# A change to a kernel

A Trainium2 kernel in raw Bass for eight cores. Each change is traced through the code before it is run; then its result is given, and at the end why.

## The inputs

From the reference program:

~~~python
kernel_name = 'mk_conv_preact_d2_conv_nchw1024_ae31a1'
~~~

The reference program's inputs, by name, type and shape, before any split over the cores:

~~~text
x: float32 [128, 1024, 14, 14]
L1_conv_w1: float32 [256, 1024, 1, 1]
L1_conv_w2: float32 [256, 256, 3, 3]
L1_conv_w3: float32 [1024, 256, 1, 1]
L1_conv_g1: float32 [256]
L1_conv_b1: float32 [256]
L1_conv_m1: float32 [256]
L1_conv_v1: float32 [256]
L1_conv_g2: float32 [256]
L1_conv_b2: float32 [256]
L1_conv_m2: float32 [256]
L1_conv_v2: float32 [256]
L1_conv_g3: float32 [1024]
L1_conv_b3: float32 [1024]
L1_conv_m3: float32 [1024]
L1_conv_v3: float32 [1024]
~~~

## The kernel

This version passes the check below. Parts that the changes do not touch are left out, as marked.

~~~python
from contextlib import ExitStack
import concourse.bass as bass
from concourse import mybir
F32 = mybir.dt.float32
F32R = mybir.dt.float32r
ALU = mybir.AluOpType
ACT = mybir.ActivationFunctionType
CORES = 8
P = 128
SIDE = 14
S = SIDE * SIDE
C = 1024
CJ = C // P
MID = 256
# ... lines 15 to 20 stand in the diff
ROW = 2 * SIDE
WARM_UPS = 12, 10
GROUP_PARTS = 4
GN_EPS = 1e-5
BN_EPS = 1e-5
W1, W2, W3 = CJ * MID, MC * TAPS * MID, MC * C
# ... lines 27 to 32 stand in the diff
    pairs = samples // 2
    x_rows = x.rearrange("n (p j) h w -> n p (j h w)", j=CJ)
    out_pairs = out.rearrange("(q s) (p j) h w -> q p s (j h w)", s=2, j=CJ)
    with ExitStack() as ctx:
        def sb(name, shape, dt=F32):
            return ctx.enter_context(nc.sbuf_tensor(name, shape, dt))
        def sem(name):
            return ctx.enter_context(nc.semaphore(name))
        x_ring = sb("x_ring", [P, SLOTS, 2, CJ, S])
        fa = sb("fa", [P, CJ, 2, S], F32R)
# ... lines 43 to 53 stand in the diff
        minus_half_eye = sb("minus_half_eye", [P, P])
        m0 = sb("m0", [P, 2])
        m1 = sb("m1", [S1, 2])
        sq0 = sb("sq0", [P, 2])
# ... lines 58 to 76 left out
        scale = [sb(f"scale{n}", [P, SLOTS, 2]) for n in range(2)]
# ... lines 78 to 83 left out
        bn_scale = sb("bn_scale", [P, BN_COLS])
        bn_shift = sb("bn_shift", [P, BN_COLS])
        conv_ps = [ctx.enter_context(nc.psum_tensor(f"conv_ps{b}", [P, 512], F32)) for b in range(BANKS)]
# ... lines 87 to 89 left out
        eye = eye_once_twice[:, 0]
        dist0 = const[:, 0:S]
        dist1 = const[0:S1, S:S + S1]
        group_mean = const[:, S + S1:CONSTS]
# ... lines 94 to 105 stand in the diff
            return fa_second if n == 1 else fa
        def f_signals(norm, n, half=1):
            if n >= 2:
                return n + 3
            return 2 * n + half + 1 if norm == 0 else n + 2 * half + 1
        def f_js(n, half):
            return slice(half * CJ // 2, (half + 1) * CJ // 2) if n < 2 else slice(0, CJ)
# ... lines 113 to 117 left out
        def corner_of(n):
            return conv_ps[BANKS - 1] if n == 1 else corner_ps
# ... lines 120 to 122 left out
        w1_loaded, w2_loaded, w3_loaded = sem("w1_loaded"), sem("w2_loaded"), sem("w3_loaded")
        x_half_loaded = [sem(f"x_half_loaded{s}") for s in range(2)]
        const_loaded = sem("const_loaded")
        group_mean_loaded = sem("group_mean_loaded")
        eye_loaded = sem("eye_loaded")
        bn_loaded = sem("bn_loaded")
        eye_done = sem("eye_done")
# ... lines 130 to 135 stand in the diff
        moments_chain = sem("moments_chain")
        moments_done = [sem(f"moments_done{n}") for n in range(2)]
        group_summed = [sem(f"group_summed{n}") for n in range(2)]
        var_chain = [sem(f"var_chain{n}") for n in range(2)]
# ... lines 140 to 146 left out
        f_hi = [sem(f"f{n}_hi") for n in (1, 2)]
        f_lo = [sem(f"f{n}_lo") for n in (1, 2)]
# ... lines 149 to 153 left out
        clamped = sem("clamped")
# ... lines 155 to 160 left out
        gain_done = sem("gain_done")
        x1_done = sem("x1_done")
        u_terms = sem("u_terms")
        u_done = sem("u_done")
# ... lines 165 to 172 stand in the diff
        def after(eng, s, value):
# ... lines 174 to 182 stand in the diff
            def load(n):
                slot, s = n // 2 % SLOTS, n % 2
                sp.dma_start(x_ring[:, slot, s].rearrange("p j n -> p (j n)"), x_rows[n]
                             ).then_inc(x_loaded[slot][s], 16)
            sp.dma_start(bn_in[:, :, :], bn).then_inc(bn_loaded, 16)
            for n in range(2):
                js = CJ // 2 * S
                for half, loaded in enumerate((x_half_loaded[n], x_loaded[0][n])):
                    sp.dma_start(x_ring[:, 0, n].rearrange("p j n -> p (j n)")[:, half * js:(half + 1) * js],
                                 x_rows[n][:, half * js:(half + 1) * js]).then_inc(loaded, 16)
# ... lines 193 to 196 left out
            sp.dma_start(w1_raw, weights[:, 0:W1]).then_inc(w1_loaded, 16)
            load(2)
            load(3)
            sp.dma_start(staging[:, W1 + P:W1 + P + W2], weights[:, W1:W1 + W2]).then_inc(w2_loaded, 16)
            sp.dma_start(w3_raw, weights[:, W1 + W2:]).then_inc(w3_loaded, 16)
            sp.wait_ge(eye_done, 1)
            sp.wait_ge(w1_lo, 1)
            sp.wait_ge(w2_lo, 1)
            load(4)
            load(5)
            sp.wait_ge(w2_lo, MC)
            load(6)
            load(7)
            def store(t, half, parts=2, part=None):
                part = half if part is None else part
                js = slice(part * CJ // parts, (part + 1) * CJ // parts)
                sp.wait_ge(added, CJ * t + js.stop)
                sp.dma_start(out_pairs[t][:, :, js.start * S:js.stop * S],
                             x_ring[:, t % SLOTS, :, js].rearrange("p s j n -> p s (j n)")
                             ).then_inc(stored[half][t % SLOTS], 16)
            for t in range(pairs):
                if valid(t + 4):
                    if t == 0:
                        sp.wait_ge(w3_lo, 1)
                    for half in range(2):
                        after(sp, stored[half][(t + 4) % SLOTS], 16 * ((t + 4) // SLOTS))
# ... lines 223 to 227 left out
            for part in range(4):
                store(pairs - 1, part // 2, parts=4, part=part)
            for half in range(2):
                for i in range(SLOTS):
                    sp.wait_ge(stored[half][i], 16 * (len(range(i, pairs, SLOTS)) + (i == (pairs - 1) % SLOTS)))
        @block.gpsimd
        def _(pool):
            nc.gpsimd.memset(ones[:, :], 1.0).then_inc(ones_done, 1)
            def u_terms_of(t):
                pool.wait_ge(scale_done[1], t + 1)
                pool.wait_ge(neg_mean_done[1], t + 1)
                after(pool, u_done, 2 * t)
                slot = t % SLOTS
                nc.gpsimd.tensor_tensor(u_scale[:, :], scale[1][:, slot], ones[:, 0:1].to_broadcast([P, 2]), ALU.add)
                nc.gpsimd.tensor_tensor(u_mean[:, :], neg_mean[0][:, slot], neg_mean[1][:, slot], ALU.add
                                        ).then_inc(u_terms, 1)
                pool.wait_ge(u_terms, 2 * t + 1)
                nc.gpsimd.tensor_tensor(u_shift[:, :, :], bn_shift[:, BN_LAST:].unsqueeze(1).to_broadcast([P, 2, CJ]),
                                        u_mean[:, :].unsqueeze(2).to_broadcast([P, 2, CJ]), ALU.subtract
                                        ).then_inc(u_terms, 1)
            def u_of(n):
                pool.wait_ge(u_terms, 2 * (n // 2) + 2)
                pool.wait_ge(f_lo[1], f_signals(1, n))
                at = x_ring[:, n // 2 % SLOTS, n % 2]
                for j in range(CJ):
# ... lines 253 to 271 stand in the diff
                                    w3_parts[0].rearrange("p k j o -> p (k j o)").bitcast(F32), ALU.subtract
                                    ).then_inc(w3_lo, 1)
# ... lines 274 to 279 stand in the diff
            def root_var(n, j):
                act.wait_ge(var_done[n], j + 1)
                nc.scalar.activation(std[n][:, :], var[n][:, :], ACT.Sqrt).then_inc(std_done[n], 1)
            def center(norm, n):
                act.wait_ge(neg_mean_done[norm], n // 2 + 1)
                at = x_ring[:, n // 2 % SLOTS, n % 2]
                nc.scalar.activation(at, at, ACT.Identity, bias=neg_mean[norm][:, n // 2 % SLOTS, n % 2:n % 2 + 1]
                                     ).then_inc(centered[norm], 1)
            def f1_hi_of(n, half=1):
                act.wait_ge(*centered_ready(0, n))
                act.wait_ge(scale_done[0], n // 2 + 1)
                after(act, gram_done, n if n >= 3 else n - 1)
                js = f_js(n, half)
                nc.scalar.activation(fa_of(n)[:, js, 0], x_ring[:, n // 2 % SLOTS, n % 2, js], ACT.Identity,
                                     scale=scale[0][:, n // 2 % SLOTS, n % 2:n % 2 + 1]).then_inc(f_hi[0], 1)
            def f2_hi_of(n, half=1):
                act.wait_ge(*centered_ready(1, n))
                act.wait_ge(scale_done[1], n // 2 + 1)
                if n >= 2:
                    act.wait_ge(filled[bank_of(1, 1)], uses_of(n // 2 - 1, 1, 1) + 1)
                js = f_js(n, half)
                nc.scalar.activation(fb_hi[:, n % 2, js], x_ring[:, n // 2 % SLOTS, n % 2, js], ACT.Identity,
                                     scale=scale[1][:, n // 2 % SLOTS, n % 2:n % 2 + 1]).then_inc(f_hi[1], 1)
            def copy_hl(n):
                act.wait_ge(diag_done, n + 1)
                after(act, clamped, n - 1)
                nc.scalar.activation(hl0[:, n % 2], gram_ps[n % 2][:, S:2 * S], ACT.Copy)
                nc.scalar.activation(hl1[:, n % 2], corner_of(n)[0:S1, S1:S1 + S], ACT.Copy).then_inc(hl_copied, 1)
            def root_d(n):
                s = n % 2
                act.wait_ge(clamped, n + 1)
                nc.scalar.activation(d0[:, s], d0[:, s], ACT.Sqrt, bias=sq0[:, s:s + 1], scale=-1.0)
                nc.scalar.activation(d1[:, s], d1[:, s], ACT.Sqrt, bias=sq1[:, s:s + 1], scale=-1.0
                                     ).then_inc(rooted, 1)
            def square_of_x1(n):
                s = n % 2
                act.wait_ge(x1_done, n + 1)
                after(act, group_summed[1], n // 2)
                after(act, moments_done[1], n)
                nc.scalar.activation(square_dump[:, :, :], x_ring[:, n // 2 % SLOTS, s], ACT.Square,
                                     scale=(CJ * S) ** -0.5, accum_out=moments[1][:, s, 1:2]
                                     ).then_inc(moments_done[1], 1)
            def gain_of(n):
                s = n % 2
                act.wait_ge(m_spread, n + 1)
# ... lines 325 to 361 stand in the diff
                                     conv_ps[bank][:, 0:2 * S].rearrange("p (n s) -> p s n", s=2),
                                     ACT.Square, bias=1.0).then_inc(squared[bank], 1)
# ... lines 364 to 376 stand in the diff
                    root_var(0, t + 2)
# ... lines 378 to 400 stand in the diff
                    square3(t, 0)
                if b:
                    f2_hi_of(n + 1)
                for j in range(0 if e else 1, CJ):
                    square3(t, j)
            def w3_hi_of():
                act.wait_ge(w3_loaded, 16)
                act.wait_ge(gram_done, 2)
# ... lines 409 to 416 stand in the diff
            root_var(0, 0)
            center(0, 0)
            for n in range(2):
                for half in range(2):
                    f1_hi_of(n, half)
            act.wait_ge(w1_loaded, 16)
            nc.scalar.activation(w1_parts[0][:, :, :], w1_raw.rearrange("p (j o) -> p j o", j=CJ), ACT.Copy
# ... lines 424 to 436 left out
            for half in range(2):
                f2_hi_of(0, half)
                f2_hi_of(1, half)
# ... lines 440 to 446 left out
        def _(dve):
            def batchnorm():
# ... lines 449 to 451 left out
                nc.vector.tensor_tensor(bn_scale[:, :], bn_in[:, 3, :], bn_std[:, :], ALU.mult).then_inc(bn_chain, 1)
                dve.wait_ge(bn_chain, 3)
                nc.vector.tensor_tensor(bn_scale[:, :], bn_scale[:, :], bn_std[:, :], ALU.mult).then_inc(bn_chain, 1)
                dve.wait_ge(bn_chain, 4)
                nc.vector.tensor_scalar(bn_scale[:, :], bn_scale[:, :], -0.5, 1.5, ALU.mult, ALU.add
                                        ).then_inc(bn_chain, 1)
                dve.wait_ge(bn_chain, 5)
                nc.vector.tensor_tensor(bn_std[:, :], bn_scale[:, :], bn_std[:, :], ALU.mult).then_inc(bn_chain, 1)
                dve.wait_ge(bn_chain, 6)
                nc.vector.tensor_tensor(bn_scale[:, :], bn_in[:, 0, :], bn_std[:, :], ALU.mult).then_inc(bn_chain, 1)
                dve.wait_ge(bn_chain, 7)
                nc.vector.tensor_tensor(bn_shift[:, :], bn_in[:, 2, :], bn_scale[:, :], ALU.mult).then_inc(bn_chain, 1)
                dve.wait_ge(bn_chain, 8)
                nc.vector.tensor_tensor(bn_shift[:, :], bn_in[:, 1, :], bn_shift[:, :], ALU.subtract).then_inc(bn_chain, 1)
            def stat_pieces(n, which=range(STAT_PIECES)):
                slot, s = n // 2 % SLOTS, n % 2
                row = x_ring[:, slot, s].rearrange("p (a j) n -> p a (j n)", a=STAT_PIECES)
                for a in which:
                    if n < 2 and a == 0:
                        dve.wait_ge(x_half_loaded[s], 16)
                    elif a == 0 or n < 2 and a == STAT_PIECES // 2:
                        dve.wait_ge(x_loaded[slot][s], 16 * (n // 2 // SLOTS) + 16)
                    last = nc.vector.bn_stats(pieces[:, s, a, :], row[:, a])
                if which[-1] == STAT_PIECES - 1:
                    last.then_inc(pieces_done, 1)
            def moments_of(j):
                dve.wait_ge(pieces_done, 2 * j + 2)
                for s in range(2):
                    last = nc.vector.bn_aggr(moments[0][:, s, :], pieces[:, s].rearrange("p a e -> p (a e)"))
                last.then_inc(moments_chain, 1)
                dve.wait_ge(moments_chain, 2 * j + 1)
                nc.vector.tensor_tensor(mean_sq[0][:, :], moments[0][:, :, 0], moments[0][:, :, 0], ALU.mult
                                        ).then_inc(moments_chain, 1)
                dve.wait_ge(moments_chain, 2 * j + 2)
                nc.vector.tensor_tensor(moments[0][:, :, 1], moments[0][:, :, 1], mean_sq[0][:, :], ALU.add
                                        ).then_inc(moments_done[0], 1)
            def x1_of(n):
                s = n % 2
                dve.wait_ge(gain_done, n + 1)
                after(dve, group_summed[1], n // 2)
                at = x_ring[:, n // 2 % SLOTS, s]
                nc.vector.tensor_tensor_reduce(out=at, in0=at, in1=gain[:, s].unsqueeze(1).to_broadcast([P, CJ, S]),
                                               scale=1.0, scalar=0.0, op0=ALU.mult, op1=ALU.add,
                                               accum_out=moments[1][:, s, 0:1]).then_inc(x1_done, 1)
            def group_var(n, j):
# ... lines 497 to 501 left out
                nc.vector.tensor_scalar(neg_mean[n][:, j % SLOTS], group[n][:, :, 0], -share, None, ALU.mult
                                        ).then_inc(neg_mean_done[n], 1)
                nc.vector.scalar_tensor_tensor(mean_sq[n][:, :], group[n][:, :, 0], share * share, group[n][:, :, 0],
                                               ALU.mult, ALU.mult).then_inc(var_chain[n], 1)
                dve.wait_ge(var_chain[n], 3 * j + 2)
                nc.vector.tensor_tensor(var[n][:, :], group[n][:, :, 1], mean_sq[n][:, :], ALU.subtract
                                        ).then_inc(var_chain[n], 1)
                dve.wait_ge(var_chain[n], 3 * j + 3)
                nc.vector.tensor_scalar(var[n][:, :], var[n][:, :], 0.0, GN_EPS, ALU.max, ALU.add
                                        ).then_inc(var_done[n], 1)
            def scale_of(n, j):
# ... lines 513 to 515 left out
                nc.vector.tensor_tensor(mean_sq[n][:, :], var[n][:, :], rec[n][:, :], ALU.mult
                                        ).then_inc(scale_chain[n], 1)
                dve.wait_ge(scale_chain[n], 4 * j + 2)
                nc.vector.tensor_tensor(mean_sq[n][:, :], mean_sq[n][:, :], rec[n][:, :], ALU.mult
                                        ).then_inc(scale_chain[n], 1)
                dve.wait_ge(scale_chain[n], 4 * j + 3)
                nc.vector.tensor_scalar(mean_sq[n][:, :], mean_sq[n][:, :], -0.5, 1.5, ALU.mult, ALU.add
                                        ).then_inc(scale_chain[n], 1)
                dve.wait_ge(scale_chain[n], 4 * j + 4)
                nc.vector.tensor_tensor(scale[n][:, j % SLOTS], mean_sq[n][:, :], rec[n][:, :], ALU.mult
                                        ).then_inc(scale_done[n], 1)
            def f_lo_of(norm, n, half=1):
                slot, s = n // 2 % SLOTS, n % 2
                js = f_js(n, half)
                if norm == 0:
                    hi, lo = fa_of(n)[:, js, 0], fa_of(n)[:, js, 1]
                else:
                    hi, lo = fb_hi[:, s, js], fb_lo[:, s, js]
                dve.wait_ge(f_hi[norm], f_signals(norm, n, half))
                nc.vector.scalar_tensor_tensor(lo, x_ring[:, slot, s, js], scale[norm][:, slot, s:s + 1], hi.bitcast(F32),
                                               ALU.mult, ALU.subtract).then_inc(f_lo[norm], 1)
            def diag_of(n):
                s = n % 2
                dve.wait_ge(gram_done, n + 1)
                after(dve, diag_done, n)
                nc.vector.tensor_tensor_reduce(
                    out=dump0[:, :, :], in0=gram_ps[s][:, 0:2 * S].rearrange("p (a n) -> p a n", a=2)[:, :, 0:P],
                    in1=eye_once_twice[:, :, :].bitcast(F32),
                    scale=1.0, scalar=0.0, op0=ALU.mult, op1=ALU.add, accum_out=sq0[:, s:s + 1])
                nc.vector.tensor_tensor_reduce(
                    out=dump1[:, :, :], in0=corner_of(n)[0:S1, 0:2 * S].rearrange("p (a n) -> p a n", a=2)[:, :, 0:S1],
                    in1=eye_once_twice[0:S1, :, 0:S1].bitcast(F32),
                    scale=1.0, scalar=0.0, op0=ALU.mult, op1=ALU.add, accum_out=sq1[:, s:s + 1]
                    ).then_inc(diag_done, 1)
            def clamp(n):
                s = n % 2
                dve.wait_ge(hl_copied, n + 1)
                dve.wait_ge(rows_added, n + 1)
                nc.vector.tensor_tensor(d0[:, s], gram_ps[s][:, 0:S], hl0[:, s].bitcast(F32), ALU.add)
                nc.vector.tensor_tensor(d1[:, s], corner_of(n)[0:S1, 0:S1], hl1[:, s, P:S].bitcast(F32), ALU.add
                                        ).then_inc(clamp_chain, 1)
                dve.wait_ge(clamp_chain, n + 1)
                nc.vector.tensor_scalar(d0[:, s], d0[:, s], 2.0, sq0[:, s:s + 1], ALU.mult, ALU.min)
                nc.vector.tensor_scalar(d1[:, s], d1[:, s], 2.0, sq1[:, s:s + 1], ALU.mult, ALU.min
                                        ).then_inc(clamped, 1)
            def damp(n):
                s = n % 2
                dve.wait_ge(rooted, n + 1)
                nc.vector.tensor_tensor_reduce(out=d0[:, s], in0=d0[:, s], in1=dist0, scale=1.0, scalar=0.0,
                                               op0=ALU.mult, op1=ALU.add, accum_out=sum0[:, s:s + 1])
                nc.vector.tensor_tensor(d1[:, s], d1[:, s], dist1, ALU.mult).then_inc(damped, 1)
            def new_m(n):
# ... lines 568 to 570 left out
                nc.vector.reciprocal(rec0[:, s:s + 1], sum0[:, s:s + 1])
                nc.vector.reciprocal(rec1[:, s:s + 1], others).then_inc(m_chain, 1)
                dve.wait_ge(m_chain, n + 1)
# ... lines 574 to 583 stand in the diff
                dve.wait_ge(squared[bank_of(3, j)], uses_of(t, 3, j) + 1)
                at = x_ring[:, t % SLOTS, :, j]
                nc.vector.scalar_tensor_tensor(at, z[:, (j + 2) % ZB].rearrange("p (s n) -> p s n", s=2),
                                               bn_scale[:, BN_LAST + j:BN_LAST + j + 1], at,
                                               ALU.mult, ALU.add).then_inc(added, 1)
            def step(t):
                b, e = valid(t + 1), valid(t + 2)
                n, n_next = 2 * t + 2, 2 * t + 4
                if e:
# ... lines 593 to 607 stand in the diff
                if b:
# ... lines 609 to 627 stand in the diff
                add_last(t, 0)
                if b:
                    f_lo_of(1, n + 1)
                for j in range(1, CJ):
                    add_last(t, j)
            def center(norm, n):
                slot, s = n // 2 % SLOTS, n % 2
                dve.wait_ge(neg_mean_done[norm], n // 2 + 1)
                at = x_ring[:, slot, s]
                nc.vector.tensor_scalar(at, at, neg_mean[norm][:, slot, s:s + 1], None, ALU.add
# ... lines 638 to 649 left out
            nc.vector.tensor_scalar(eye_once_twice[:, 1], eye_raw, 2.0, None, ALU.mult)
            nc.vector.tensor_scalar(minus_half_eye[:, :], eye_raw, -0.5, None, ALU.mult).then_inc(eye_done, 1)
            for n in range(2):
                for half in range(2):
                    f_lo_of(0, n, half)
# ... lines 655 to 658 left out
            clamp(0)
            stat_pieces(3, range(0, 1))
            clamp(1)
# ... lines 662 to 677 left out
            for half in range(2):
                f_lo_of(1, 0, half)
                f_lo_of(1, 1, half)
            f_lo_of(0, 2)
# ... lines 682 to 684 left out
        def _(pe):
            def gram(n):
                s, f = n % 2, fa_of(n)
                after(pe, gain_done, n - 1)
                for c in range(CJ):
                    if c == 0 or n < 2 and c == CJ // 2:
                        pe.wait_ge(f_lo[0], f_signals(0, n, 2 * c // CJ if n < 2 else 1))
                    nc.tensor.matmul(gram_ps[s][:, 0:2 * S], f[:, c, 0, 0:P], f[:, c].rearrange("p a n -> p (a n)"),
                                     start=c == 0, stop=False, skip_group_check=True)
                after(pe, clamped, n if n >= 3 else n - 1)
                for c in range(CJ):
                    last = nc.tensor.matmul(corner_of(n)[0:S1, 0:S1 + S], f[:, c, 0, P:S],
                                            f[:, c].rearrange("p a n -> p (a n)")[:, P:2 * S],
                                            start=c == 0, stop=False, skip_group_check=True)
                last.then_inc(gram_done, 1)
            def spread_pixels(n, of0, of1, by, start):
                s = n % 2
                nc.tensor.matmul(gram_ps[s][:, 0:P], of0[:, s:s + 1].to_broadcast([P, P]), by, start=start, stop=False,
                                 skip_group_check=True)
                return nc.tensor.matmul(gram_ps[s][:, P:S], of1[:, s:s + 1].to_broadcast([S1, P]), by[0:S1, 0:S1],
                                        start=False, stop=True, skip_group_check=True)
            def add_rows(n):
# ... lines 707 to 709 left out
                nc.tensor.matmul(gram_ps[s][:, 0:P], hl0[:, s, 0:P], eye, start=False, stop=False,
                                 skip_group_check=True)
                nc.tensor.matmul(gram_ps[s][:, P:S], hl1[:, s, 0:P], eye[0:S1, 0:S1], start=False, stop=False,
                                 skip_group_check=True)
                nc.tensor.matmul(corner_of(n)[0:S1, 0:S1], hl1[:, s, P:S], eye[0:S1, 0:S1], start=False, stop=False,
                                 skip_group_check=True)
                spread_pixels(n, sq0, sq1, minus_half_eye[:, :], start=False)
                nc.tensor.matmul(corner_of(n)[0:S1, 0:S1], sq1[:, s:s + 1].to_broadcast([S1, S1]),
                                 minus_half_eye[0:S1, 0:S1], start=False, stop=True, skip_group_check=True
# ... lines 719 to 738 left out
            def conv1(t, m):
                bank = bank_of(1, m)
                if t == 0 and m == 0:
                    pe.wait_ge(w1_lo, 1)
                after(pe, squared[bank], uses_of(t, 1, m))
                for part in range(2):
                    if m == 0 and (t == 0 or part == 0):
                        pe.wait_ge(f_hi[1], f_signals(1, 2 * t + 1, part if t == 0 else 1))
                    for w in range(2):
                        for j in range(part * CJ // 2, (part + 1) * CJ // 2):
                            nc.tensor.matmul(conv_ps[bank][:, 0:2 * S], w1[w][:, j, m * P:(m + 1) * P], fb[0][:, :, j],
                                             start=(j == 0 and w == 0), stop=False)
                for j in range(CJ):
                    if m == 0 and (j == 0 or t == 0 and j == CJ // 2):
                        pe.wait_ge(f_lo[1], f_signals(1, 2 * t + 1, 2 * j // CJ if t == 0 else 1))
# ... lines 754 to 792 stand in the diff
                if MC - 1 in inputs:
                    last.then_inc(filled[bank], 1)
            def warm_up(times):
                for _ in range(times):
                    nc.tensor.matmul(conv_ps[0][:, 0:P], group_mean, group_mean, start=True, stop=True)
            def step(t):
# ... lines 799 to 802 left out
                    gram(n)
                conv1(t, 1)
                if e:
# ... lines 806 to 831 stand in the diff
                    gram(n_next)
                for j in range(BANKS):
                    conv3(t, j, inputs=[1])
                for j in range(BANKS, CJ):
# ... lines 836 to 854 left out
def constants():
    import numpy as np
    at = np.stack(np.meshgrid(np.arange(SIDE), np.arange(SIDE), indexing="ij")).reshape(2, -1)
    d2 = ((at[:, :, None] - at[:, None, :]) ** 2).sum(0).astype(np.float32)
    dist = np.exp(-d2 / np.float32(2.0 * (0.15 * SIDE) ** 2)).astype(np.float32)
# ... lines 860 to 865 left out
def laid_out(inputs):
    import numpy as np
    a = {k: np.asarray(v) for k, v in inputs.items()}
    w1 = a["L1_conv_w1"].reshape(MID, P, CJ).transpose(1, 2, 0).reshape(P, W1)
    w2 = a["L1_conv_w2"].reshape(MID, MC, P, TAPS).transpose(2, 1, 3, 0).reshape(P, W2)
    w3 = a["L1_conv_w3"].reshape(P, CJ, MC, P).transpose(3, 2, 1, 0).reshape(P, W3)
    bn = []
    for what in "gbmv":
        cols = [a[f"L1_conv_{what}{i}"].reshape(MC, P).T for i in (1, 2)]
        bn.append(np.concatenate(cols + [a[f"L1_conv_{what}3"].reshape(P, CJ)], axis=1))
    return {
        "x": np.ascontiguousarray(a["x"]),
        "weights": np.ascontiguousarray(np.concatenate([w1, w2, w3], axis=1)),
        "bn": np.ascontiguousarray(np.stack(bn, axis=1)),
        "identity": np.eye(P, dtype=np.float32),
        "consts": constants(),
    }
def kernel(**inputs):
# ... lines 884 to 890 stand in the diff
    args = [nc.dram_tensor(n, a.shape, F32, kind="ExternalInput").ap() for n, a in shares[0].items()]
    out = nc.dram_tensor("out", shares[0]["x"].shape, F32, kind="ExternalOutput").ap()
    build(nc, *args, out)
    r = run_bass_kernel_spmd(nc, shares, core_ids=list(range(CORES)))
    return np.concatenate([r.results[c]["out"] for c in range(CORES)], axis=0)
~~~

## The check

Each version is built for the chip and then run in the instruction-level simulator with its race detector on. The run must end, and the outputs must be finite and agree with the reference within bounds. A version can fail by a data race, a semaphore race, a deadlock, NaN or inf, wrong values, a read of memory that it has not written, or a refusal by the build. The simulator fills memory that was never written with NaN and refuses most reads of bytes that still belong to an earlier tile.

## Change 1, to the kernel above

~~~diff
--- before.py
+++ after.py
@@ -15,6 +15,9 @@
 MC = MID // P
 S1 = S - P
 TAPS = 9
+POINTS = 4
+TILES = SIDE // 2
+HALF = TILES * 2 * SIDE
 SLOTS = 5
 ZB = 4
 BANKS = 4
@@ -27,6 +30,8 @@
 BN_COLS = MC + MC + CJ
 BN_LAST = 2 * MC
 STAT_PIECES = 4
+TO_POINTS = 1, 2, 0, 3
+OF_POINTS = 0, 2, 3, 1
 CONSTS = S + S1 + P
 def build(nc, x, weights, bn, identity, consts, out):
     samples = x.shape[0]
@@ -43,11 +48,14 @@
         fb_hi = sb("fb_hi", [P, 2, CJ, S], F32R)
         fb_lo = sb("fb_lo", [P, 2, CJ, S], F32R)
         w1_parts = [sb(f"w1_{part}", [P, CJ, MID], F32R) for part in ("hi", "lo")]
-        w2_parts = [sb(f"w2_{part}", [P, MC, TAPS, MID], F32R) for part in ("hi", "lo")]
+        w2_parts = [sb(f"w2_{part}", [P, MC, POINTS, 3, MID], F32R) for part in ("hi", "lo")]
         w3_both = sb("w3_both", [P, 2, MC, CJ, P], F32R)
         w3_parts = [w3_both[:, part] for part in range(2)]
-        h_parts = sb("h_parts", [P, 2, 2, MC, 2 * S], F32R)
+        v_parts = sb("v_parts", [P, MC, 2, POINTS, HALF], F32R)
+        h_parts = sb("h_parts", [P, 2, MC, 2 * S], F32R)
+        h1 = sb("h1", [P, MC, SIDE + 2, ROW])
         z = sb("z", [P, ZB, 2 * S])
+        point_2 = sb("point_2", [P, HALF])
         const = sb("const", [P, CONSTS])
         eye_once_twice = sb("eye_once_twice", [P, 2, P], F32R)
         ones = sb("ones", [P, 1])
@@ -94,12 +102,15 @@
         staging = x_ring[:, 2:SLOTS].rearrange("p a s j n -> p (a s j n)")
         w1_raw = staging[:, 0:W1]
         eye_raw = staging[:, W1:W1 + P]
-        w2_raw = staging[:, W1 + P:W1 + P + W2].rearrange("p (k n) -> p k n", k=MC)
+        w2_raw = staging[:, W1 + P:W1 + P + W2].rearrange("p (k d n) -> p k d n", k=MC, d=3)
+        w2_row = W2 // MC // 3
+        outer_rows = h1[:, :, :, :].rearrange("p k y c -> p (k y c)")[:, 0:w2_row]
+        all_rows = z[:, :, :].rearrange("p a n -> p (a n)")[:, 0:MC * w2_row].rearrange("p (k n) -> p k n", k=MC)
         w3_raw = staging[:, W1 + P + W2:W1 + P + W2 + W3]
         w1, w2, w3 = w1_parts, w2_parts, w3_parts
         fb = (fb_hi, fb_lo)
-        h1 = [h_parts[:, 0, part].rearrange("p k (y c) -> p k y c", c=ROW) for part in range(2)]
-        h2 = [h_parts[:, 1, part] for part in range(2)]
+        h2 = [h_parts[:, part] for part in range(2)]
+        v_raw = z[:, :, :].rearrange("p a n -> p (a n)").rearrange("p (k i n) -> p k i n", k=MC, i=POINTS)
         fa_second = w3_both[:, :, :, :, :].rearrange("p a k j o -> p (a k j o)")[:, 0:CJ * 2 * S].rearrange(
             "p (j h n) -> p j h n", j=CJ, h=2)
         def fa_of(n):
@@ -130,6 +141,8 @@
         ones_done = sem("ones_done")
         w1_hi, w1_lo, w2_hi, w2_lo, w3_hi, w3_lo = (
             sem(f"w{i}_{part}_done") for i in (1, 2, 3) for part in ("hi", "lo"))
+        w2_points = sem("w2_points")
+        h1_edges = sem("h1_edges")
         bn_std_done = sem("bn_std_done")
         bn_chain = sem("bn_chain")
         pieces_done = sem("pieces_done")
@@ -165,8 +178,16 @@
         filled = [sem(f"filled{b}") for b in range(BANKS)]
         squared = [sem(f"squared{b}") for b in range(BANKS)]
         affine = [sem(f"affine{n}") for n in (1, 2)]
-        h_hi = [sem(f"h{n}_hi") for n in (1, 2)]
-        h_lo = [sem(f"h{n}_lo") for n in (1, 2)]
+        v_made = sem("v_made")
+        v_hi = sem("v_hi")
+        v_lo = sem("v_lo")
+        points_12, point_0, point_3 = sem("points_12"), sem("point_0"), sem("point_3")
+        point_2_copied = sem("point_2_copied")
+        squared_2 = sem("squared_2")
+        sums_12 = sem("sums_12")
+        even_rows, odd_rows = sem("even_rows"), sem("odd_rows")
+        h_hi = sem("h_hi")
+        h_lo = sem("h_lo")
         added = sem("added")
         def valid(j):
             return 0 <= j < pairs
@@ -174,9 +195,13 @@
             if value > 0:
                 eng.wait_ge(s, value)
         def bank_of(stage, m):
-            return m % BANKS if stage == 3 else 2 * (stage - 1) + m
+            return (0, 2, 3, 1)[m % BANKS] if stage == 3 else m
         def uses_of(t, stage, m):
-            return 3 * t + (1 + m // BANKS if stage == 3 else 0)
+            return (3 if m % BANKS in (0, 3) else 2) * t + (m // BANKS + (m % BANKS in (0, 3)) if stage == 3 else 0)
+        def points_at(m, point):
+            bank = conv_ps[(2 if m == 0 else 0) + (point in (2, 3))]
+            half = HALF * (point in (0, 3))
+            return bank[:, half:half + HALF]
         block = ctx.enter_context(nc.Block())
         @block.sync
         def _(sp):
@@ -253,19 +278,53 @@
                     last = nc.gpsimd.tensor_scalar(at[:, j], at[:, j], u_scale[:, n % 2:n % 2 + 1],
                                                    u_shift[:, n % 2, j:j + 1], ALU.mult, ALU.add)
                 last.then_inc(u_done, 1)
+            def w2_points_of(k):
+                if k == 0:
+                    pool.wait_ge(w2_loaded, 16)
+                else:
+                    pool.wait_ge(w2_points, 2)
+                nc.gpsimd.tensor_tensor(outer_rows, w2_raw[:, k, 0], w2_raw[:, k, 2], ALU.add).then_inc(w2_points, 1)
+                pool.wait_ge(w2_points, 2 * k + 1)
+                nc.gpsimd.tensor_tensor(all_rows[:, k], outer_rows, w2_raw[:, k, 1], ALU.add)
+                nc.gpsimd.tensor_tensor(w2_raw[:, k, 1], outer_rows, w2_raw[:, k, 1], ALU.subtract
+                                        ).then_inc(w2_points, 1)
             def w2_lo_of(k):
                 pool.wait_ge(w2_hi, k + 1)
-                nc.gpsimd.tensor_tensor(w2_parts[1][:, k].rearrange("p a o -> p (a o)"), w2_raw[:, k],
-                                        w2_parts[0][:, k].rearrange("p a o -> p (a o)").bitcast(F32), ALU.subtract
-                                        ).then_inc(w2_lo, 1)
+                for lo, raw, hi in ((w2_parts[1][:, k, 0:3], w2_raw[:, k], w2_parts[0][:, k, 0:3]),
+                                    (w2_parts[1][:, k, 3:4], all_rows[:, k:k + 1], w2_parts[0][:, k, 3:4])):
+                    last = nc.gpsimd.tensor_tensor(lo.rearrange("p i d o -> p (i d o)"), raw.rearrange("p i n -> p (i n)"),
+                                                   hi.rearrange("p i d o -> p (i d o)").bitcast(F32), ALU.subtract)
+                last.then_inc(w2_lo, 1)
+            def v_of(t, k):
+                pool.wait_ge(affine[0], 2 * t + k + 1)
+                after(pool, added, CJ * t)
+                if t == 0:
+                    pool.wait_ge(w2_lo, MC)
+                    pool.wait_ge(h1_edges, 1)
+                rows = h1[:, k]
+                pairs_of = rows.rearrange("p (y two) c -> p y two c", two=2)
+                nc.gpsimd.tensor_tensor(v_raw[:, k, 2:4].rearrange("p i (y c) -> p y i c", c=ROW),
+                                        pairs_of[:, 0:TILES], pairs_of[:, 1:TILES + 1], ALU.subtract)
+                nc.gpsimd.tensor_tensor(v_raw[:, k, 0].rearrange("p (y c) -> p y c", c=ROW),
+                                        pairs_of[:, 0:TILES, 1], pairs_of[:, 1:TILES + 1, 0], ALU.add)
+                nc.gpsimd.tensor_tensor(v_raw[:, k, 1].rearrange("p (y c) -> p y c", c=ROW),
+                                        pairs_of[:, 1:TILES + 1, 0], pairs_of[:, 0:TILES, 1], ALU.subtract
+                                        ).then_inc(v_made, 1)
             pool.wait_ge(w1_hi, 1)
             nc.gpsimd.tensor_tensor(w1_parts[1][:, :, :], w1_raw.rearrange("p (j o) -> p j o", j=CJ),
                                     w1_parts[0][:, :, :].bitcast(F32), ALU.subtract).then_inc(w1_lo, 1)
+            for k in range(MC):
+                w2_points_of(k)
+            pool.wait_ge(w2_points, 2 * MC)
+            nc.gpsimd.memset(h1[:, :, 0], 0.0)
+            nc.gpsimd.memset(h1[:, :, SIDE + 1], 0.0).then_inc(h1_edges, 1)
             for k in range(MC):
                 w2_lo_of(k)
             pool.wait_ge(bn_chain, 9)
             u_terms_of(0)
             u_of(0)
+            v_of(0, 0)
+            v_of(0, 1)
             u_of(1)
             pool.wait_ge(w3_hi, 1)
             nc.gpsimd.tensor_tensor(w3_parts[1].rearrange("p k j o -> p (k j o)"), w3_raw,
@@ -274,6 +333,8 @@
             for t in range(1, pairs):
                 u_terms_of(t)
                 u_of(2 * t)
+                v_of(t, 0)
+                v_of(t, 1)
                 u_of(2 * t + 1)
         @block.scalar
         def _(act):
@@ -325,37 +386,44 @@
                 after(act, x1_done, n - 1)
                 nc.scalar.activation(gain[:, s], gram_ps[s][:, 0:S], ACT.Identity, bias=1.0,
                                      scale=scale[0][:, n // 2 % SLOTS, s:s + 1]).then_inc(gain_done, 1)
-            def square(t, layer, m):
-                bank, uses = bank_of(layer, m), uses_of(t, layer, m)
+            def square1(t, m):
+                bank, uses = bank_of(1, m), uses_of(t, 1, m)
                 act.wait_ge(filled[bank], uses + 1)
-                if t == 0 and layer == 1 and m == 0:
+                if t == 0 and m == 0:
                     act.wait_ge(bn_chain, 9)
-                if layer == 1:
-                    after(act, added, CJ * (t - 1) + m + 7)
-                else:
-                    act.wait_ge(h_lo[0], 2 * t + m + 1)
-                if layer == 1:
-                    to = z[:, m].rearrange("p (n s) -> p s n", s=2)
-                    y = conv_ps[bank][:, 0:2 * S].rearrange("p (s n) -> p s n", s=2)
-                else:
-                    to, y = z[:, m], conv_ps[bank][:, 0:2 * S]
-                nc.scalar.activation(to, y, ACT.Square, bias=1.0).then_inc(squared[bank], 1)
+                    act.wait_ge(h1_edges, 1)
+                after(act, v_made, 2 * (t - 1) + m + 1)
+                rows = h1[:, m, 1:SIDE + 1].rearrange("p y c -> p (y c)")
+                nc.scalar.activation(rows.rearrange("p (n s) -> p s n", s=2),
+                                     conv_ps[bank][:, 0:2 * S].rearrange("p (s n) -> p s n", s=2),
+                                     ACT.Square, bias=1.0).then_inc(squared[bank], 1)
                 act.wait_ge(squared[bank], uses + 1)
-                col = MC * (layer - 1) + m
-                nc.scalar.activation(z[:, m], z[:, m], ACT.Identity, bias=bn_shift[:, col:col + 1],
-                                     scale=bn_scale[:, col:col + 1]).then_inc(affine[layer - 1], 1)
-            def h_hi_of(t, layer, m):
-                act.wait_ge(affine[layer - 1], 2 * t + m + 1)
-                if t > 0 and layer == 1:
-                    act.wait_ge(filled[bank_of(2, 1)], uses_of(t - 1, 2, 1) + 1)
-                elif t > 0:
-                    act.wait_ge(filled[bank_of(3, CJ - 1)], uses_of(t - 1, 3, CJ - 1) + 1)
-                nc.scalar.activation(h_parts[:, layer - 1, 0, m], z[:, m], ACT.Copy).then_inc(h_hi[layer - 1], 1)
+                nc.scalar.activation(rows, rows, ACT.Identity, bias=bn_shift[:, m:m + 1],
+                                     scale=bn_scale[:, m:m + 1]).then_inc(affine[0], 1)
+            def v_hi_of(t, k):
+                act.wait_ge(v_made, 2 * t + k + 1)
+                after(act, point_3, 2 * t)
+                nc.scalar.activation(v_parts[:, k, 0], v_raw[:, k], ACT.Copy).then_inc(v_hi, 1)
+            def copy_point_2(t, m):
+                act.wait_ge(points_12, 2 * t + m + 1)
+                after(act, odd_rows, 2 * t + m)
+                nc.scalar.activation(point_2[:, :], points_at(m, 2), ACT.Copy).then_inc(point_2_copied, 1)
+            def square2(t, m):
+                act.wait_ge(even_rows, 2 * t + m + 1)
+                act.wait_ge(odd_rows, 2 * t + m + 1)
+                nc.scalar.activation(z[:, m], z[:, m], ACT.Square, bias=1.0).then_inc(squared_2, 1)
+                act.wait_ge(squared_2, 2 * t + m + 1)
+                nc.scalar.activation(z[:, m], z[:, m], ACT.Identity, bias=bn_shift[:, MC + m:MC + m + 1],
+                                     scale=bn_scale[:, MC + m:MC + m + 1]).then_inc(affine[1], 1)
+            def h_hi_of(t, m):
+                act.wait_ge(affine[1], 2 * t + m + 1)
+                after(act, filled[bank_of(3, CJ - 1)], uses_of(t - 1, 3, CJ - 1) + 1 if t else 0)
+                nc.scalar.activation(h_parts[:, 0, m], z[:, m], ACT.Copy).then_inc(h_hi, 1)
             def square3(t, j):
                 bank, uses = bank_of(3, j), uses_of(t, 3, j)
                 act.wait_ge(filled[bank], uses + 1)
                 if 2 <= j < 4:
-                    act.wait_ge(h_lo[1], 2 * t + j - 1)
+                    act.wait_ge(h_lo, 2 * t + j - 1)
                 else:
                     after(act, added, CJ * t + j - 3)
                 nc.scalar.activation(z[:, (j + 2) % ZB].rearrange("p (s n) -> p s n", s=2),
@@ -364,13 +432,14 @@
             def step(t):
                 b, e = valid(t + 1), valid(t + 2)
                 n, n_next = 2 * t + 2, 2 * t + 4
-                square(t, 1, 0)
-                h_hi_of(t, 1, 0)
+                square1(t, 0)
                 if b:
                     f1_hi_of(n + 1)
+                v_hi_of(t, 0)
+                square1(t, 1)
+                if b:
                     copy_hl(n)
-                square(t, 1, 1)
-                h_hi_of(t, 1, 1)
+                v_hi_of(t, 1)
                 if b:
                     root_d(n)
                 if e:
@@ -378,23 +447,26 @@
                     center(0, n_next)
                 if b:
                     copy_hl(n + 1)
+                copy_point_2(t, 0)
+                if b:
                     gain_of(n)
                 if e:
                     f1_hi_of(n_next)
                 if b:
                     root_d(n + 1)
+                square2(t, 0)
+                h_hi_of(t, 0)
                 if e:
                     center(0, n_next + 1)
                 if b:
                     square_of_x1(n)
                     gain_of(n + 1)
-                square(t, 2, 0)
-                h_hi_of(t, 2, 0)
+                copy_point_2(t, 1)
                 if b:
                     square_of_x1(n + 1)
                     root_var(1, t + 1)
-                square(t, 2, 1)
-                h_hi_of(t, 2, 1)
+                square2(t, 1)
+                h_hi_of(t, 1)
                 if b:
                     f2_hi_of(n)
                 if not e:
@@ -409,8 +481,10 @@
                 nc.scalar.activation(w3_parts[0].rearrange("p k j o -> p (k j o)"), w3_raw, ACT.Copy
                                      ).then_inc(w3_hi, 1)
             def w2_hi_of(k):
-                act.wait_ge(w2_loaded, 16)
-                nc.scalar.activation(w2_parts[0][:, k].rearrange("p a o -> p (a o)"), w2_raw[:, k], ACT.Copy
+                act.wait_ge(w2_points, 2 * k + 2)
+                nc.scalar.activation(w2_parts[0][:, k, 0:3].rearrange("p i d o -> p (i d o)"),
+                                     w2_raw[:, k].rearrange("p i n -> p (i n)"), ACT.Copy)
+                nc.scalar.activation(w2_parts[0][:, k, 3].rearrange("p d o -> p (d o)"), all_rows[:, k], ACT.Copy
                                      ).then_inc(w2_hi, 1)
             act.wait_ge(bn_chain, 1)
             nc.scalar.activation(bn_std[:, :], bn_in[:, 3, :], ACT.Sqrt).then_inc(bn_std_done, 1)
@@ -574,10 +648,29 @@
                 nc.vector.tensor_scalar(m0[:, s:s + 1], sum0[:, s:s + 1], 1.0 / S, rec0[:, s:s + 1], ALU.mult, ALU.mult)
                 nc.vector.tensor_scalar(m1[:, s:s + 1], others, 1.0 / S, rec1[:, s:s + 1], ALU.mult, ALU.mult
                                         ).then_inc(m_done, 1)
-            def h_lo_of(t, layer, m):
-                dve.wait_ge(h_hi[layer - 1], 2 * t + m + 1)
-                nc.vector.tensor_tensor(h_parts[:, layer - 1, 1, m], z[:, m], h_parts[:, layer - 1, 0, m].bitcast(F32),
-                                        ALU.subtract).then_inc(h_lo[layer - 1], 1)
+            def v_lo_of(t, k):
+                dve.wait_ge(v_hi, 2 * t + k + 1)
+                nc.vector.tensor_tensor(v_parts[:, k, 1], v_raw[:, k], v_parts[:, k, 0].bitcast(F32), ALU.subtract
+                                        ).then_inc(v_lo, 1)
+            def rows_of(t, m):
+                y = z[:, m].rearrange("p (y two c) -> p two y c", two=2, c=ROW)
+                def tiles(ap):
+                    return ap.rearrange("p (y c) -> p y c", c=ROW)
+                dve.wait_ge(point_2_copied, 2 * t + m + 1)
+                nc.vector.tensor_tensor(y[:, 0], tiles(points_at(m, 1)), tiles(point_2[:, :]), ALU.add)
+                nc.vector.tensor_tensor(y[:, 1], tiles(points_at(m, 1)), tiles(point_2[:, :]), ALU.subtract
+                                        ).then_inc(sums_12, 1)
+                dve.wait_ge(sums_12, 2 * t + m + 1)
+                dve.wait_ge(point_0, 2 * t + m + 1)
+                nc.vector.scalar_tensor_tensor(y[:, 0], y[:, 0], 0.5, tiles(points_at(m, 0)), ALU.mult, ALU.add
+                                               ).then_inc(even_rows, 1)
+                dve.wait_ge(point_3, 2 * t + m + 1)
+                nc.vector.scalar_tensor_tensor(y[:, 1], y[:, 1], 0.5, tiles(points_at(m, 3)), ALU.mult, ALU.subtract
+                                               ).then_inc(odd_rows, 1)
+            def h_lo_of(t, m):
+                dve.wait_ge(h_hi, 2 * t + m + 1)
+                nc.vector.tensor_tensor(h_parts[:, 1, m], z[:, m], h_parts[:, 0, m].bitcast(F32),
+                                        ALU.subtract).then_inc(h_lo, 1)
             def add_last(t, j):
                 if j == 0:
                     dve.wait_ge(u_done, 2 * t + 2)
@@ -593,15 +686,16 @@
                     stat_pieces(n_next)
                     stat_pieces(n_next + 1)
                     moments_of(t + 2)
-                h_lo_of(t, 1, 0)
+                if b:
+                    f_lo_of(0, n + 1)
+                v_lo_of(t, 0)
                 if b:
                     diag_of(n)
-                    f_lo_of(0, n + 1)
-                    clamp(n)
                 if e:
                     group_var(0, t + 2)
-                h_lo_of(t, 1, 1)
-                if b:
+                v_lo_of(t, 1)
+                if b:
+                    clamp(n)
                     damp(n)
                 if e:
                     scale_of(0, t + 2)
@@ -609,19 +703,22 @@
                     new_m(n)
                     diag_of(n + 1)
                     clamp(n + 1)
+                rows_of(t, 0)
+                if b:
                     damp(n + 1)
                     x1_of(n)
                     new_m(n + 1)
+                h_lo_of(t, 0)
                 if e:
                     f_lo_of(0, n_next)
                 if b:
                     x1_of(n + 1)
-                h_lo_of(t, 2, 0)
-                if b:
                     group_var(1, t + 1)
+                rows_of(t, 1)
+                if b:
                     center(1, n)
                     scale_of(1, t + 1)
-                h_lo_of(t, 2, 1)
+                h_lo_of(t, 1)
                 if b:
                     center(1, n + 1)
                     f_lo_of(1, n)
@@ -754,39 +851,44 @@
                     last = nc.tensor.matmul(conv_ps[bank][:, 0:2 * S], w1[0][:, j, m * P:(m + 1) * P], fb[1][:, :, j],
                                             start=False, stop=(j == CJ - 1))
                 last.then_inc(filled[bank], 1)
-            def conv2(t, m, k, dys=(1, 0, 2)):
-                bank = bank_of(2, m)
-                if t == 0 and m == 0 and 1 in dys:
+            def conv2(t, m, k, points):
+                if t == 0 and m == 0 and 1 in points:
                     pe.wait_ge(w2_lo, k + 1)
-                if t == 0 and m == 1 and k == 0 and 1 in dys:
-                    pe.wait_ge(clamped, 2)
-                if k == 0 and 1 in dys:
-                    after(pe, squared[bank], uses_of(t, 2, m))
-                if m == 0 and 1 in dys:
-                    pe.wait_ge(h_lo[0], 2 * t + k + 1)
-                for dy in dys:
-                    top, bottom = max(1 - dy, 0), SIDE - max(dy - 1, 0)
+                if k == 0 and 1 in points:
+                    if m == 0:
+                        after(pe, squared[bank_of(3, 5)], uses_of(t, 3, 1))
+                        after(pe, squared[bank_of(3, 6)], uses_of(t, 3, 2))
+                    else:
+                        for bank in range(2):
+                            pe.wait_ge(squared[bank], uses_of(t, 1, bank) + 1)
+                if m == 0 and 1 in points:
+                    pe.wait_ge(v_lo, 2 * t + k + 1)
+                for point in points:
+                    at, of = TO_POINTS.index(point), OF_POINTS.index(point)
                     for dx in (1, 0, 2):
                         left, right = max(1 - dx, 0), SIDE - max(dx - 1, 0)
-                        to = conv_ps[bank][:, 0:2 * S].rearrange("p (y c) -> p y c", c=ROW)[
-                            :, top:bottom, 2 * left:2 * right]
+                        to = points_at(m, point).rearrange("p (y c) -> p y c", c=ROW)[:, :, 2 * left:2 * right]
                         for i, (w, f) in enumerate(PRODUCTS):
-                            last = nc.tensor.matmul(to, w2[w][:, k, 3 * dy + dx, m * P:(m + 1) * P],
-                                                    h1[f][:, k, top + dy - 1:bottom + dy - 1,
-                                                          2 * (left + dx - 1):2 * (right + dx - 1)],
-                                                    start=(k == 0 and dy == 1 and dx == 1 and i == 0),
-                                                    stop=(k == MC - 1 and dy == 2 and dx == 2 and i == 2))
-                if k == MC - 1 and 2 in dys:
-                    last.then_inc(filled[bank], 1)
+                            v = v_parts[:, k, f, at].rearrange("p (y c) -> p y c", c=ROW)
+                            last = nc.tensor.matmul(to, w2[w][:, k, of, dx, m * P:(m + 1) * P],
+                                                    v[:, :, 2 * (left + dx - 1):2 * (right + dx - 1)],
+                                                    start=(k == 0 and point in (1, 2) and dx == 1 and i == 0),
+                                                    stop=(k == MC - 1 and dx == 2 and i == 2),
+                                                    skip_group_check=True)
+                    if k == MC - 1 and point != 1:
+                        last.then_inc((point_0, None, points_12, point_3)[point], 1)
             def conv3(t, j, inputs=range(MC)):
                 bank = bank_of(3, j)
                 if t == 0 and j == 0 and 0 in inputs:
                     pe.wait_ge(w3_lo, 1)
                 if 0 in inputs:
-                    after(pe, squared[bank], uses_of(t, 3, j))
+                    if j < BANKS:
+                        pe.wait_ge(even_rows if bank in (0, 2) else odd_rows, 2 * t + (2 if bank in (0, 1) else 1))
+                    else:
+                        pe.wait_ge(squared[bank], uses_of(t, 3, j))
                 for k in inputs:
                     if j == 0:
-                        pe.wait_ge(h_lo[1], 2 * t + k + 1)
+                        pe.wait_ge(h_lo, 2 * t + k + 1)
                     for i, (w, f) in enumerate(PRODUCTS):
                         last = nc.tensor.matmul(conv_ps[bank][:, 0:2 * S], w3[w][:, k, j], h2[f][:, k],
                                                 start=(k == 0 and i == 0), stop=(k == MC - 1 and i == 2))
@@ -806,26 +908,25 @@
                     sum_group(0, t + 2)
                 if b:
                     add_rows(n)
-                conv2(t, 0, 0, (1,))
-                if b:
                     gram(n + 1)
+                conv2(t, 0, 0, (1, 2))
+                if b:
                     sum_rows(n)
-                conv2(t, 0, 0, (0, 2))
+                conv2(t, 0, 0, (0, 3))
                 if b:
                     spread_m(n)
                     add_rows(n + 1)
-                conv2(t, 0, 1, (1, 0))
+                conv2(t, 0, 1, (1, 2, 0, 3))
                 if b:
                     sum_rows(n + 1)
-                conv2(t, 0, 1, (2,))
-                conv2(t, 1, 0, (1,))
+                conv2(t, 1, 0, (1, 2))
+                conv2(t, 1, 1, (1, 2))
                 if b:
                     spread_m(n + 1)
-                conv2(t, 1, 0, (0, 2))
-                conv2(t, 1, 1, (1, 0))
+                conv2(t, 1, 0, (0, 3))
+                conv2(t, 1, 1, (0, 3))
                 if b:
                     sum_group(1, t + 1)
-                conv2(t, 1, 1, (2,))
                 for j in range(BANKS):
                     conv3(t, j, inputs=[0])
                 if e:
@@ -884,7 +985,7 @@
     import numpy as np
     import concourse.bacc as bacc
     from concourse.bass_utils import run_bass_kernel_spmd
-    nc = bacc.Bacc("TRN2", target_bir_lowering=False, num_devices=CORES)
+    nc = bacc.Bacc("TRN2", target_bir_lowering=False, num_devices=CORES, dynamic_dma_scratch_size=1024)
     whole = laid_out(inputs)
     share = whole["x"].shape[0] // CORES
     shares = [dict(whole, x=whole["x"][c * share:(c + 1) * share]) for c in range(CORES)]
~~~

### Trace

1. Hunks in order.
- Constants: `POINTS`=4, `TILES`=7, `HALF`=7·28=196; `TO_POINTS`, `OF_POINTS`.
- SBUF: `w2_parts` grows to 12 slices; `v_parts`, `h1`, `point_2` are new; `h_parts` keeps layer 2 only.
- Views: `outer_rows` in `h1`; `all_rows` and `v_raw` in `z`.
- About fifteen semaphores are added and four removed; `bank_of`, `uses_of` and `points_at` change the bank map.
- Pool: `w2_points_of`, `w2_lo_of`, `v_of`, edge memsets.
- ACT: `square1`, `v_hi_of`, `copy_point_2`, `square2`, `h_hi_of`, new order.
- DVE: `v_lo_of`, `rows_of`, `h_lo_of`, new order.
- PE: `conv2` by points, `conv3` waits, new order, `wait_ge(clamped, 2)` removed.
- Build: DMA scratch of 1024.

2. Is the algebra right? `OF_POINTS.index` sends points 0,1,2,3 to weight slots 0,3,1,2: g0, g0+g1+g2 (`all_rows`), g0+g2−g1 (the rewritten `w2_raw[:, k, 1]`), g2. `TO_POINTS.index` sends them to 2,0,1,3: d0−d2, d1+d2, d2−d1, d1−d3. `rows_of` forms 0.5(p1+p2)+p0 and 0.5(p1−p2)−p3. These are the two output rows of the transformed 3-tap convolution, with the halving moved to the end. The values agree.

3. Do the views fit? `w2_row`=4608/2/3=768. `outer_rows` needs 768 of 896 in `h1`; `all_rows` needs 1536 of 1568 in `z`. `v_raw` is [2,4,196]=1568, so k=0 lies over z0,z1 and k=1 over z2,z3. `pairs_of` is [8,2,28]; slices 0:7 and 1:8 match seven tiles.

4. Weight preparation: `w2_points` reaches 1 after the outer sum, 2 after the in-place subtract, and k=1 takes it to 4. ACT waits for 2k+2, Pool waits for `w2_hi`, and only then increments `w2_lo`. `h1` edges are cleared after `w2_points` reaches 4, and `v_of(0, ...)` waits for `w2_lo` 2 and `h1_edges`. Loads 4 and 5 overwrite slot 2 (elements 0–3135), touching w2 k=0 only, after `w2_lo` 1; loads 6 and 7 wait for 2. No stale read remains.

5. Reuse of `z`. `v_of(t)` waits for `added` 8t. `rows_of(t, 0)` writes z0 after `point_2_copied`, hence after conv2 waited for both `v_lo` values, so the readers of `v_raw[0]` are finished. `square3` j=0 and j=1 write z2 and z3 after conv3 filled, later still; j=2,3 wait for `h_lo`. `h1` is rewritten after `v_made` 2(t−1)+m+1, `v_parts` after `point_3` 2t, and `point_2` after `odd_rows` 2t+m. All hold at t=0, a middle t and the last.

6. Bank counts. Banks 0 and 1 are filled three times per t (conv1, j, j+4); banks 2 and 3 twice. `uses_of` gives 3t, 3t+1, 3t+2 and 2t, 2t+1 respectively. conv2 m=0 takes banks 2 and 3 after 2t squares each; m=1 takes banks 0 and 1 after 3t+1. conv3 j=0..3 uses banks 0,2,3,1 and waits for even 2t+2, even 2t+1, odd 2t+1, odd 2t+2. Each matches the owner of that bank.

7. Removed `clamped` wait: `corner_of(1)` is bank 3, now written by conv2(0, 0). Can it overtake `clamp(1)`? conv1(0, 0) already waits for `f_hi[1]` of sample 1, which needs the second norm's statistics, hence the gain of sample 1, hence its `rooted` and `clamped`. The chain orders it.

8. Written bits: points 1 and 0 share a bank, as do 2 and 3. `start` is set once, at k=0, dx=1, on points 1 and 2. Points 0 and 3 come later; their first dx=1 matmul covers the full width over cleared bits and overwrites. The PSUM page of the Trainium skill permits two groups on disjoint columns with a single first flag. The sums are sound.

9. Deadlock, step with b and e: `square1` → `v_of` → `v_hi_of` → `v_lo_of`; `diag_of(n)` precedes `copy_hl(n)`, then `add_rows`, `clamp(n)`, `gram(n + 1)`. conv2 on m=0 feeds `copy_point_2(t, 0)` and `rows_of(t, 0)`. `spread_m(n + 1)` follows `new_m(n + 1)`, which follows `sum_rows(n + 1)`. `group_var(1, t + 1)` needs `square_of_x1(n + 1)`, which ACT issues after `copy_point_2(t, 1)`, itself fed by points already done. No cycle appears.

10. Space: growth is 12288+12544−6272+3584+784=22928 bytes per partition; the smaller scratch may return 15360. Buffers in left-out lines prevent a total. Operands: each DVE instruction has at most one PSUM tensor, since point 2 is copied to SBUF first.

11. What orders reads of points 1 and 2 against writes of points 0 and 3? `points_at(1, 1)` and `points_at(1, 0)` are the halves of bank 0; points 2 and 3 are the halves of bank 1. PE increments `points_12` on point 2's last matmul, then runs `conv2(t, 1, 0, (0, 3))` and `conv2(t, 1, 1, (0, 3))` with no wait on `point_2_copied` or `sums_12`. ACT meanwhile runs `copy_point_2(t, 1)` on bank 1 after `points_12` alone. DVE runs `rows_of`, reading point 1 in bank 0 after `point_2_copied` alone; its `point_0` wait comes after these two reads.

12. For m=0 the shape is the same: `(1, 2, 0, 3)` raises `points_12` after point 2, then writes point 0 in bank 2 and point 3 in bank 3, while ACT may read bank 3 and DVE bank 2. `spread_m(n + 1)` between the m=1 calls waits on other data, and is absent in the last trip. No line closes this.

13. The columns are disjoint, so bytes alone show no overlap. The PSUM page says a TensorE write and a VectorE or ScalarE read of one bank and quadrant collide even at disjoint columns, and that guards must go by bank. All 128 partitions are involved, so all quadrants coincide.

14. Weighing: values, counts, slot reuse and waits close. The unordered sharing of banks 0–3 between PE writes and ACT or DVE reads is the one open place, and it recurs for every pair. The forecast is a PSUM bank conflict; the remaining doubt is whether the detector judges PSUM by bank or only by bytes, and the space total.

Verdict before the run: it fails with a data race (chance of passing: 45 in 100).

### Result

The version failed with a data race.

~~~text
PsumBankConflict: PSUM bank conflict (core 0): Activation READ(conv_ps3) and the earlier PE WRITE(conv_ps3) both use PSUM bank 3, partitions 0-31, and nothing orders them: the earlier instruction is PE instruction #246 and engine Activation is only synchronized with PE instructions through #228.
Prior Instruction I-2933 :  PE Matmult out=[dt.float32@conv_ps3_set+196:[[512, 128], [28, 7], [1, 26]]] in=[dt.float32r@v_parts_set+2158:[[3136, 128], [28, 7], [1, 26]], dt.float32r@w2_lo_set+5120:[[6144, 128], [1, 128]]] start_tensor_calc=False stop_tensor_calc=True tile_size=(128, 128) tile_position=(0, 0)  update:S[point_3]++1
Current Instruction I-568 : ACT Activation wait:S[points_12]>=1 out=[dt.float32@point_2_set:[[196, 128], [1, 196]]] in=[dt.float32@conv_ps3_set:[[512, 128], [1, 196]], 0, 1, 0] func=ActivationFunctionType.Copy  update:S[point_2_copied]++1
~~~

## Trying a fix

Steps 11 and 12 found it: PE #246 raises `point_3` while writing column 196 of `conv_ps3`; the `copy_point_2` read waits only for `points_12`, reaching #228. It must wait for `point_3`; `rows_of` inherits that order through `point_2_copied`, for both values of m.

~~~diff
--- before.py
+++ after.py
@@ -406,5 +406,5 @@
                 nc.scalar.activation(v_parts[:, k, 0], v_raw[:, k], ACT.Copy).then_inc(v_hi, 1)
             def copy_point_2(t, m):
-                act.wait_ge(points_12, 2 * t + m + 1)
+                act.wait_ge(point_3, 2 * t + m + 1)
                 after(act, odd_rows, 2 * t + m)
                 nc.scalar.activation(point_2[:, :], points_at(m, 2), ACT.Copy).then_inc(point_2_copied, 1)
~~~

The count 2t+m+1 of `point_3` follows every write of that m into both its banks, and `conv3` waits for the row sums before reusing them. The new risk is a cycle: for m=1, PE passes `spread_m(n + 1)` first, but ACT's earlier `gain_of(n + 1)` already needs that. None appears. Values behind the single start flag and unprinted waits remain the doubt. Chance of passing: 84 in 100.

The patched version failed with a data race.

~~~text
PsumBankConflict: PSUM bank conflict (core 0): PE WRITE(conv_ps1) and the earlier Activation READ(conv_ps1) both use PSUM bank 1, partitions 0-31, and nothing orders them: the earlier instruction is Activation instruction #76 and engine PE is only synchronized with Activation instructions through #73. Two engines may not access one 2048-byte PSUM bank within the same 32-partition quadrant at the same time, reads included and whether or not their bytes overlap (here partitions 0-127 on Activation and 0-127 on PE): the bank is one single-ported RAM per partition and the hardware does not arbitrate. On trn2 the NEFF runs to completion and NRT reports TRAINIUM_NC_ERROR_TYPE_PSUM_COLLISION (NRT_EXEC_COMPLETED_WITH_ERR, code 1004), a colliding read can return corrupted data and a colliding Activation or DVE write is mostly dropped; measured for every pairing of a PE write, an Activation read or write and a DVE read or write in one block, clean across quadrants and across banks. Order the two with a semaphore wait, or put them on different banks. (neuron-cc's scheduler fences such pairs, in
~~~

### A second try, on top of the first

The first fault is gone and one it hid now shows: the PE write of `conv_ps1` is ordered only through Activation #73, while the earlier read is #76. Bank 1 is filled and squared three times per t: `conv1(t, 1)`, j=3 and j=7. `uses_of(t, 1, 1)` nevertheless gives 2t, since its test `m % BANKS in (0, 3)` picks the banks by the j of stage 3, whereas stage 1 has `bank_of` equal to m. So step 6 fails for m=1. At t=1 `conv1(1, 1)` waits for `squared[1]` 2, the square of j=3, instead of 3, the square of j=7; likely #73 is j=4, awaited through bank 0. The same count misleads `square1`, `conv2` and `f2_hi_of`. Stage 1 must always count 3t; mending `uses_of` serves all of them.

~~~diff
--- before.py
+++ after.py
@@ -198,5 +198,6 @@
             return (0, 2, 3, 1)[m % BANKS] if stage == 3 else m
         def uses_of(t, stage, m):
-            return (3 if m % BANKS in (0, 3) else 2) * t + (m // BANKS + (m % BANKS in (0, 3)) if stage == 3 else 0)
+            return (3 if stage == 1 or m % BANKS in (0, 3) else 2) * t + (
+                m // BANKS + (m % BANKS in (0, 3)) if stage == 3 else 0)
         def points_at(m, point):
             bank = conv_ps[(2 if m == 0 else 0) + (point in (2, 3))]
~~~

Stage 1 now gives 3t on banks 0 and 1, stage 3 is unchanged, so `conv1(t, 1)` waits for j=7 of the pair before, and `square1`, `f2_hi_of` and `conv2` wait for count 3t+1, which `conv1(t, 1)` and its square supply. Each raised count is reached earlier in program order, so no cycle should arise. The doubt is values not yet compared and waits in left-out lines. Chance of passing: 88 in 100.

The patched version passed the check.

The run confirms both repairs together and the values; nothing was run on a chip. The patch cures both faults but gives up the overlap of `copy_point_2` and of the first sums in `rows_of` with the matmuls of points 0 and 3. Point 3 shares the bank of point 2 and point 0 the bank of point 1, so those reads may not run beside those writes. No printed line waits for `points_12` any more. The first try's "waits only for `points_12`" leaves out the `odd_rows` wait, absent at t=0, m=0. That #73 is j=4 was inferred: ACT issues j=4 to j=7 in a row, so it holds if #76 is j=7; the message names neither. No run singles out the effect on `square1`, `conv2` or `f2_hi_of`.

## Why change 1 failed

The rule comes from the PSUM page: two engines that access one bank and quadrant at the same time collide, even at disjoint columns. Before the change each m of `conv2` had one bank, and `filled` rose after its last matmul, so no reader came early. The second fault has the rule that a use count must number the uses of the bank that `bank_of` returns; before, it rose by 3 per t for all banks. With the first fault a chip would be harmed when the accesses overlap: the page reports `PSUM_COLLISION` and wrong data for such readers.

The trace in hindsight. The forecast was right. Steps 11 to 13 decided the first fault; step 12 names the reported pair, bank 3 at m=0.

Step 6 is false where it says of conv2 "m=1 takes banks 0 and 1 after 3t+1", and where it gives "3t, 3t+1, 3t+2" for both banks: for bank 1 the failing version's stage 1 gives 2t. The run of the first try showed the `conv1` side of this. `square1` had it too: at t=1 `square1(1, 1)` waits for `filled[1]` 3, already met by t=0; no run shows that side on its own. The patched version counts 3t there.

Step 14's claim that the counts close and its "the one open place" are false for that reason. Step 11's "after `points_12` alone" leaves out the `odd_rows` wait in `copy_point_2(t, 1)`; that wait covers `rows_of(t, 0)` and does not order the pair. The build doubt of step 10 is settled.

To carry over. When two results share a PSUM bank and quadrant, check that the accesses of any two engines there are ordered, reads included, even where their columns differ. When a bank map changes, evaluate its use count for every stage and m, not just m=0.
